# A change to a kernel

A Trainium2 kernel in Tile. Each change is traced through the code before it is run; then its result is given, and at the end why.

## The kernel

This version passes the check below.

~~~python
from contextlib import ExitStack
import concourse.bass as bass
import concourse.tile as tile
from concourse import mybir
from concourse._compat import with_exitstack
from concourse.masks import make_identity
FP = mybir.dt.float32
BF = mybir.dt.bfloat16
HF = mybir.dt.float16
AF = mybir.ActivationFunctionType
OP = mybir.AluOpType
AX = mybir.AxisListType
PSUM = bass.MemoryType.PSUM
P = 128
D = 256
KC = D // P
QB = 4
QW = QB * P
CW = 1024
FAR = -1.0e30
LOWEST = -3.0e38
EPS = 1e-5
@with_exitstack
def kernel_body(
    ctx: ExitStack,
    tc: tile.TileContext,
    x: bass.AP,
    adj: bass.AP,
    adjT: bass.AP,
    w0: bass.AP,
    a0: bass.AP,
    wq1: bass.AP,
    bq1: bass.AP,
    wk1: bass.AP,
    bk1: bass.AP,
    wv1: bass.AP,
    bv1: bass.AP,
    w2: bass.AP,
    a2: bass.AP,
    wq3T: bass.AP,
    wk3T: bass.AP,
    out: bass.AP,
):
    nc = tc.nc
    N = x.shape[0]
    NT = N // P
    NB = N // QW
    NCH = N // CW
    CT = CW // P
    const = ctx.enter_context(tc.tile_pool(name="const", bufs=1))
    feat = ctx.enter_context(tc.tile_pool(name="feat", bufs=1))
    ident = const.tile([P, P], FP, name="ident")
    make_identity(nc, ident)
    eps = const.tile([P, 1], FP, name="eps")
    nc.vector.memset(eps, EPS)
    X = feat.tile([P, NT, D + 1], FP, name="X")
    xv = x.rearrange("(t p) d -> p t d", p=P)
    for b in range(NB):
        nc.sync.dma_start(X[:, b * QB:(b + 1) * QB, :D], xv[:, b * QB:(b + 1) * QB, :])
    nc.vector.memset(X[:, :, D:], 1.0)
    stats = feat.tile([P, NT, 2], FP, name="stats")
    rstd = feat.tile([P, NT], FP, name="rstd")
    def load_w(pool, w, name):
        sb = pool.tile([P, KC, w.shape[1]], FP, name=name)
        nc.scalar.dma_start(sb, w.rearrange("(c p) f -> p c f", p=P))
        return sb
    def spread(pool, ap, dims, shape, name):
        sb = pool.tile(shape, FP, name=name)
        nc.scalar.dma_start(sb, bass.AP(tensor=ap.tensor, offset=ap.offset, ap=[[0, P]] + dims))
        return sb
    def transposed_block(sb, ps, b):
        xT = sb.tile([P, KC, QW], FP, name="xT")
        for c in range(KC):
            pt = ps.tile([P, QB, P], FP, name="px")
            for k in range(QB):
                nc.tensor.transpose(pt[:, k, :], X[:, b * QB + k, c * P:(c + 1) * P], ident)
            if c % 2:
                nc.scalar.copy(xT[:, c, :], pt.rearrange("p k i -> p (k i)"))
            else:
                nc.vector.tensor_copy(xT[:, c, :], pt.rearrange("p k i -> p (k i)"))
        return xT
    def row_stats(sb, y, t):
        st = sb.tile([P, 6], FP, name="bn")
        nc.vector.bn_stats(st, y)
        nc.vector.bn_aggr(stats[:, t, :], st)
    def finish_stats():
        nc.scalar.activation(rstd, stats[:, :, 1], AF.Sqrt, bias=eps)
        nc.vector.reciprocal(rstd, rstd)
    def normalise(y, t):
        nc.vector.tensor_scalar(y, y, stats[:, t, 0:1], rstd[:, t:t + 1], OP.subtract, OP.mult)
    def layernorm():
        finish_stats()
        for t in range(NT):
            normalise(X[:, t, :D], t)
    def weighted_sum(ps, sb, acc, z, V, h, d, H, c, n):
        g = n // P
        for s in range(CW // n):
            pt = ps.tile([P, g, P], FP, name="pz")
            j0 = c * CT + s * g
            for k in range(g):
                nc.tensor.transpose(pt[:, k, :], z[:, (j0 + k) * P:(j0 + k + 1) * P], ident)
            zT = sb.tile([P, g, P], FP, name="zT")
            if (c * (CW // n) + s) % 2:
                nc.scalar.copy(zT, pt)
            else:
                nc.vector.tensor_copy(zT, pt)
            for k in range(g):
                j = j0 + k
                nc.tensor.matmul(acc[:, h * d:(h + 1) * d], zT[:, k, :], V[:, j, h * d:(h + 1) * d],
                                 start=(h == 0 and j == 0), stop=(h == H - 1 and j == NT - 1),
                                 skip_group_check=True)
    def pipelined(units, first, pieces, second, last, lag):
        ready = []
        for u in units:
            first(u)
            for c in range(NCH):
                pieces(u, c)
                ready.append((u, c))
                if len(ready) > lag:
                    second(*ready.pop(0))
            last(u)
        for r in ready:
            second(*r)
    def additive_attention(w, a_src, a_dst, H, slope):
        d = D // H
        with ExitStack() as lay:
            keep = lay.enter_context(tc.tile_pool(name="ga_keep", bufs=1))
            Wh = keep.tile([P, NT, D], FP, name="Wh")
            src = keep.tile([P, NT, H], FP, name="src")
            dst = keep.tile([P, NT, H], FP, name="dst")
            dst_row = keep.tile([P, H, N], FP, name="dst_row")
            with tc.tile_pool(name="ga_w", bufs=1) as wp, \
                 tc.tile_pool(name="ga_in", bufs=2) as sb, \
                 tc.tile_pool(name="ga_ps", bufs=2, space=PSUM) as ps:
                w_sb = load_w(wp, w, "w_sb")
                src_w = spread(wp, *a_src, [P, H, d], "src_w")
                dst_w = spread(wp, *a_dst, [P, H, d], "dst_w")
                for b in range(NB):
                    xT = transposed_block(sb, ps, b)
                    for k in range(QB):
                        t = b * QB + k
                        pw = ps.tile([P, D], FP, name="pw")
                        for c in range(KC):
                            nc.tensor.matmul(pw, xT[:, c, k * P:(k + 1) * P], w_sb[:, c, :],
                                             start=(c == 0), stop=(c == KC - 1))
                        nc.scalar.copy(Wh[:, t, :], pw)
                        wh = Wh[:, t, :].rearrange("p (h d) -> p h d", h=H)
                        for vec, to in ((src_w, src), (dst_w, dst)):
                            prod = sb.tile([P, H, d], FP, name="prod")
                            nc.vector.tensor_tensor(prod, wh, vec, OP.mult)
                            nc.vector.tensor_reduce(to[:, t, :], prod, AX.X, OP.add)
                for h in range(H):
                    for c in range(NCH):
                        pb = ps.tile([P, CT, P], FP, name="pb")
                        for k in range(CT):
                            t = c * CT + k
                            nc.tensor.transpose(pb[:, k, :], dst[:, t, h:h + 1].to_broadcast([P, P]), ident)
                        nc.scalar.copy(dst_row[:, h, c * CW:(c + 1) * CW], pb.rearrange("p k i -> p (k i)"))
            zp = lay.enter_context(tc.tile_pool(name="ga_z", bufs=2))
            sb = lay.enter_context(tc.tile_pool(name="ga_sb", bufs=2))
            ps = lay.enter_context(tc.tile_pool(name="ga_pz", bufs=2, space=PSUM))
            pa = lay.enter_context(tc.tile_pool(name="ga_pa", bufs=2, space=PSUM))
            far, den, acc, z, sh = {}, {}, {}, {}, {}
            def first(u):
                t, h = u
                if h == 0:
                    far[t] = sb.tile([P, N], BF, name="far")
                    nc.gpsimd.dma_start(far[t], adj[t * P:(t + 1) * P, :], max_dma_last_dim=8192)
                    nc.vector.tensor_scalar(far[t], far[t], -1.0, -FAR, OP.add, OP.mult)
                    den[t] = sb.tile([P, H, NCH], FP, name="den")
                z[u] = zp.tile([P, N], FP, name="z")
                top = sb.tile([P, 1], FP, name="top")
                nc.vector.tensor_tensor_reduce(z[u], dst_row[:, h, :], far[t], 1.0, LOWEST,
                                               OP.add, OP.max, top)
                s = src[:, t, h:h + 1]
                e = sb.tile([P, 1], FP, name="e")
                nc.vector.tensor_add(e, top, s)
                m = sb.tile([P, 1], FP, name="m")
                nc.vector.scalar_tensor_tensor(m, e, slope, e, OP.mult, OP.max)
                hi = sb.tile([P, 1], FP, name="hi")
                nc.vector.tensor_sub(hi, s, m)
                lo = sb.tile([P, 1], FP, name="lo")
                nc.vector.scalar_tensor_tensor(lo, s, slope, m, OP.mult, OP.subtract)
                sh[u] = hi, lo
            def scores(u, c):
                hi, lo = sh[u]
                zc = z[u][:, c * CW:(c + 1) * CW]
                low = sb.tile([P, CW], FP, name="low")
                nc.scalar.activation(low, zc, AF.Identity, bias=lo, scale=slope)
                nc.vector.scalar_tensor_tensor(zc, zc, hi, low, OP.add, OP.max)
                nc.scalar.activation(zc, zc, AF.Exp, accum_out=den[u[0]][:, u[1], c:c + 1])
            def sums(u, c):
                t, h = u
                if h == 0 and c == 0:
                    acc[t] = pa.tile([P, D], FP, name="acc")
                weighted_sum(ps, sb, acc[t], z[u], Wh, h, d, H, c, CW)
                if h == H - 1 and c == NCH - 1:
                    rden = sb.tile([P, H], FP, name="rden")
                    nc.vector.tensor_reduce(rden, den[t], AX.X, OP.add)
                    nc.vector.reciprocal(rden, rden)
                    o = sb.tile([P, D], FP, name="o")
                    nc.vector.tensor_tensor(o.rearrange("p (h d) -> p h d", h=H),
                                            acc[t].rearrange("p (h d) -> p h d", h=H),
                                            rden.unsqueeze(2).to_broadcast([P, H, d]), OP.mult)
                    neg = sb.tile([P, D], FP, name="neg")
                    nc.vector.tensor_scalar_min(neg, o, 0.0)
                    nc.scalar.activation(neg, neg, AF.Exp)
                    nc.vector.tensor_scalar_max(o, o, 0.0)
                    nc.vector.scalar_tensor_tensor(o, neg, -1.0, o, OP.add, OP.add)
                    nc.vector.tensor_add(X[:, t, :D], X[:, t, :D], o)
                    row_stats(sb, X[:, t, :D], t)
            pipelined([(t, h) for t in range(NT) for h in range(H)], first, scores, sums, lambda u: None, 2)
            layernorm()
    def multi_head_attention():
        H = 4
        d = D // H
        HP = P // d
        with ExitStack() as lay:
            keep = lay.enter_context(tc.tile_pool(name="mh_keep", bufs=1))
            zp = lay.enter_context(tc.tile_pool(name="mh_z", bufs=3))
            sb = lay.enter_context(tc.tile_pool(name="mh_sb", bufs=2))
            kT = keep.tile([P, KC, N], FP, name="kT")
            V = keep.tile([P, NT, D], FP, name="V")
            wq_sb = load_w(keep, wq1, "wq_sb")
            bq_sb = keep.tile([P, KC], FP, name="bq_sb")
            nc.scalar.dma_start(bq_sb, bq1)
            qscale = d ** -0.5
            nc.vector.tensor_scalar_mul(bq_sb, bq_sb, qscale)
            with tc.tile_pool(name="mh_w", bufs=1) as wp, \
                 tc.tile_pool(name="mh_ps", bufs=2, space=PSUM) as ps:
                wk_sb = load_w(wp, wk1, "wk_sb")
                wv_sb = load_w(wp, wv1, "wv_sb")
                bk_sb = wp.tile([P, KC], FP, name="bk_sb")
                nc.scalar.dma_start(bk_sb, bk1)
                bv_sb = spread(wp, bv1, [[1, D]], [P, D], "bv_sb")
                for b in range(NB):
                    xT = transposed_block(sb, ps, b)
                    for o in range(KC):
                        pk = ps.tile([P, QW], FP, name="pk")
                        for c in range(KC):
                            nc.tensor.matmul(pk, wk_sb[:, c, o * P:(o + 1) * P], xT[:, c, :],
                                             start=(c == 0), stop=(c == KC - 1))
                        nc.scalar.activation(kT[:, o, b * QW:(b + 1) * QW], pk, AF.Identity,
                                             bias=bk_sb[:, o:o + 1])
                    for k in range(QB):
                        pv = ps.tile([P, D], FP, name="pv")
                        for c in range(KC):
                            nc.tensor.matmul(pv, xT[:, c, k * P:(k + 1) * P], wv_sb[:, c, :],
                                             start=(c == 0), stop=(c == KC - 1))
                        nc.vector.tensor_add(V[:, b * QB + k, :], pv, bv_sb)
            pq = lay.enter_context(tc.tile_pool(name="mh_pq", bufs=2, space=PSUM))
            ps = lay.enter_context(tc.tile_pool(name="mh_pz", bufs=2, space=PSUM))
            pa = lay.enter_context(tc.tile_pool(name="mh_pa", bufs=1, space=PSUM))
            px = lay.enter_context(tc.tile_pool(name="mh_px", bufs=1, space=PSUM))
            qT, far, den, acc, z, top = {}, {}, {}, {}, {}, {}
            def first(u):
                t, h = u
                b = t // QB
                if h == 0 and t % QB == 0:
                    xT = transposed_block(sb, px, b)
                    qT[b] = sb.tile([P, KC, QW], FP, name="qT")
                    for o in range(KC):
                        p = px.tile([P, QW], FP, name="px")
                        for c in range(KC):
                            nc.tensor.matmul(p, wq_sb[:, c, o * P:(o + 1) * P], xT[:, c, :],
                                             start=(c == 0), stop=(c == KC - 1))
                        nc.scalar.activation(qT[b][:, o, :], p, AF.Identity,
                                             bias=bq_sb[:, o:o + 1], scale=qscale)
                if h == 0:
                    far[t] = sb.tile([P, N], HF, name="far")
                    nc.gpsimd.dma_start(far[t], adjT[t * P:(t + 1) * P, :], max_dma_last_dim=8192)
                    nc.vector.tensor_scalar(far[t], far[t], -1.0, 10000.0, OP.add, OP.mult)
                    den[t] = sb.tile([P, H], FP, name="den")
                z[u] = zp.tile([P, N], FP, name="z")
                top[u] = sb.tile([P, NCH], FP, name="top")
            def scores(u, c):
                t, h = u
                r = slice((h % HP) * d, (h % HP + 1) * d)
                i = t % QB
                p = pq.tile([P, CW], FP, name="p")
                for s in range(CW // 512):
                    j = c * CW + s * 512
                    nc.tensor.matmul(p[:, s * 512:(s + 1) * 512], qT[t // QB][r, h // HP, i * P:(i + 1) * P],
                                     kT[r, h // HP, j:j + 512], start=True, stop=True)
                nc.vector.tensor_tensor_reduce(z[u][:, c * CW:(c + 1) * CW], p, far[t][:, c * CW:(c + 1) * CW],
                                               1.0, LOWEST, OP.add, OP.max, top[u][:, c:c + 1])
            def exps(u):
                t, h = u
                neg = sb.tile([P, 1], FP, name="neg")
                nc.vector.tensor_reduce(neg, top[u], AX.X, OP.max, negate=True)
                nc.scalar.activation(z[u], z[u], AF.Exp, bias=neg, accum_out=den[t][:, h:h + 1])
            def sums(u, c):
                t, h = u
                if h == 0 and c == 0:
                    acc[t] = pa.tile([P, D], FP, name="acc")
                weighted_sum(ps, sb, acc[t], z[u], V, h, d, H, c, 512)
                if h == H - 1 and c == NCH - 1:
                    rden = sb.tile([P, H], FP, name="rden")
                    nc.vector.reciprocal(rden, den[t])
                    o = sb.tile([P, D], FP, name="o")
                    nc.vector.tensor_tensor(o.rearrange("p (h d) -> p h d", h=H),
                                            acc[t].rearrange("p (h d) -> p h d", h=H),
                                            rden.unsqueeze(2).to_broadcast([P, H, d]), OP.mult)
                    nc.vector.tensor_add(X[:, t, :D], X[:, t, :D], o)
                    row_stats(sb, X[:, t, :D], t)
            pipelined([(t, h) for t in range(NT) for h in range(H)], first, scores, sums, exps, NCH + 1)
            layernorm()
    def cosine_attention():
        MJ = 8
        with ExitStack() as lay:
            keep = lay.enter_context(tc.tile_pool(name="co_keep", bufs=1))
            T = {n: keep.tile([P, N], FP, name=f"{n}T") for n in "qk"}
            Y = keep.tile([P, NT, D], FP, name="Y")
            with tc.tile_pool(name="co_w", bufs=1) as wp, \
                 tc.tile_pool(name="co_in", bufs=2) as sb, \
                 tc.tile_pool(name="co_ps", bufs=2, space=PSUM) as ps:
                w_sb = {"q": load_w(wp, wq3T, "wq3"), "k": load_w(wp, wk3T, "wk3")}
                rows = {n: wp.tile([P, NT, P], FP, name=f"{n}rows") for n in "qk"}
                norm = wp.tile([P, 2, NT], FP, name="norm")
                for b in range(NB):
                    xT = transposed_block(sb, ps, b)
                    for k in range(QB):
                        t = b * QB + k
                        for i, n in enumerate("qk"):
                            pr = ps.tile([P, P], FP, name="pr")
                            for c in range(KC):
                                nc.tensor.matmul(pr, xT[:, c, k * P:(k + 1) * P], w_sb[n][:, c, :],
                                                 start=(c == 0), stop=(c == KC - 1))
                            nc.vector.tensor_copy(rows[n][:, t, :], pr)
                            sq = sb.tile([P, P], FP, name="sq")
                            nc.scalar.activation(sq, pr, AF.Square, accum_out=norm[:, i, t:t + 1])
                nc.scalar.activation(norm, norm, AF.Sqrt)
                nc.vector.tensor_scalar_max(norm, norm, 1e-4)
                nc.vector.reciprocal(norm, norm)
                for i, n in enumerate("qk"):
                    for t in range(NT):
                        nc.vector.tensor_scalar_mul(rows[n][:, t, :], rows[n][:, t, :], norm[:, i, t:t + 1])
                    for b in range(NB):
                        pt = ps.tile([P, QB, P], FP, name="px")
                        for k in range(QB):
                            nc.tensor.transpose(pt[:, k, :], rows[n][:, b * QB + k, :], ident)
                        nc.scalar.copy(T[n][:, b * QW:(b + 1) * QW], pt.rearrange("p k i -> p (k i)"))
            sb = lay.enter_context(tc.tile_pool(name="co_sb", bufs=3))
            ps = lay.enter_context(tc.tile_pool(name="co_pz", bufs=3, space=PSUM))
            pa = lay.enter_context(tc.tile_pool(name="co_pa", bufs=1, space=PSUM))
            edges = adjT.rearrange("(t p) i -> p t i", p=P)
            mask, acc, prob = {}, {}, {}
            def weights(u):
                b, j = u
                cols = slice(b * QW, (b + 1) * QW)
                if j % MJ == 0:
                    mask[b, j // MJ] = sb.tile([P, MJ, QW], BF, name="mask")
                    nc.gpsimd.dma_start(mask[b, j // MJ], edges[:, j:j + MJ, cols])
                p = ps.tile([P, QW], FP, name="p")
                nc.tensor.matmul(p, T["q"][:, j * P:(j + 1) * P], T["k"][:, cols], start=True, stop=True)
                prob[u] = sb.tile([P, QW], FP, name="prob")
                nc.scalar.activation(prob[u], p, AF.Exp)
                nc.vector.tensor_tensor(prob[u], prob[u], mask[b, j // MJ][:, j % MJ, :], OP.mult)
            def sums(u):
                b, j = u
                if j == 0:
                    acc[b] = [pa.tile([P, D + 1], FP, name=f"acc{k}") for k in range(QB)]
                for k in range(QB):
                    nc.tensor.matmul(acc[b][k], prob[u][:, k * P:(k + 1) * P], X[:, j, :],
                                     start=(j == 0), stop=(j == NT - 1))
                if j < NT - 1:
                    return
                for k in range(QB):
                    t = b * QB + k
                    den = acc[b][k][:, D:]
                    some = sb.tile([P, 1], FP, name="some")
                    nc.vector.tensor_scalar(some, den, 0.0, None, OP.is_gt)
                    own = sb.tile([P, 1], FP, name="own")
                    nc.vector.tensor_scalar(own, some, -0.5, 2.0, OP.mult, OP.add)
                    safe = sb.tile([P, 1], FP, name="safe")
                    nc.vector.tensor_scalar(safe, some, -1.0, 1.0, OP.mult, OP.add)
                    nc.vector.tensor_add(safe, safe, den)
                    nc.vector.reciprocal(safe, safe)
                    half = sb.tile([P, 1], FP, name="half")
                    nc.vector.scalar_tensor_tensor(half, safe, 0.5, some, OP.mult, OP.mult)
                    nc.vector.tensor_scalar_mul(Y[:, t, :], X[:, t, :D], own)
                    nc.vector.scalar_tensor_tensor(Y[:, t, :], acc[b][k][:, :D], half, Y[:, t, :],
                                                   OP.mult, OP.add)
                    row_stats(sb, Y[:, t, :], t)
            units = [(b, j) for b in range(NB) for j in range(NT)]
            LAG = 2
            for i in range(len(units) + LAG):
                if i < len(units):
                    weights(units[i])
                if i >= LAG:
                    sums(units[i - LAG])
            finish_stats()
            ov = out.rearrange("(t p) d -> p t d", p=P)
            for b in range(NB):
                for k in range(QB):
                    normalise(Y[:, b * QB + k, :], b * QB + k)
                nc.sync.dma_start(ov[:, b * QB:(b + 1) * QB, :], Y[:, b * QB:(b + 1) * QB, :])
    d0 = a0.shape[1] // 2
    src0 = [[2 * d0, 4], [1, d0]]
    additive_attention(w0, (a0, src0), (a0[:, d0:], src0), 4, 0.2)
    multi_head_attention()
    additive_attention(w2, (a2, [[D, 1], [1, D]]), (a2[D:], [[D, 1], [1, D]]), 1, 0.01)
    cosine_attention()
def kernel(**inputs):
    import numpy as np
    import concourse.bacc as bacc
    from concourse.bass_utils import run_bass_kernel_spmd
    given = {name: np.asarray(a) for name, a in inputs.items()}
    arrays = {
        "x": given["x"],
        "adj": given["adj"],
        "adjT": given["adj"].T,
        "w0": given["L0_gnn_W"],
        "a0": given["L0_gnn_a"],
        "wq1": given["L1_gnn_Wq"],
        "bq1": given["L1_gnn_bq"].reshape(KC, P).T,
        "wk1": given["L1_gnn_Wk"],
        "bk1": given["L1_gnn_bk"].reshape(KC, P).T,
        "wv1": given["L1_gnn_Wv"],
        "bv1": given["L1_gnn_bv"],
        "w2": given["L2_gnn_W"],
        "a2": given["L2_gnn_a"].reshape(2 * D),
        "wq3T": given["L3_gnn_Wq"].T,
        "wk3T": given["L3_gnn_Wk"].T,
    }
    arrays = {f"in_{name}": np.ascontiguousarray(a) for name, a in arrays.items()}
    nc = bacc.Bacc("TRN2", target_bir_lowering=False, num_devices=1)
    args = [nc.dram_tensor(name, a.shape, mybir.dt.from_np(a.dtype), kind="ExternalInput").ap()
            for name, a in arrays.items()]
    out = nc.dram_tensor("out", arrays["in_x"].shape, FP, kind="ExternalOutput").ap()
    with tile.TileContext(nc) as tc:
        kernel_body(tc, *args, out)
    return run_bass_kernel_spmd(nc, [arrays], core_ids=[0]).results[0]["out"]
~~~

## The check

Each version is built for the chip and then run in the instruction-level simulator with its race detector on. The run must end, and the outputs must be finite and agree with the reference within bounds. A version can fail by a data race, a semaphore race, a deadlock, NaN or inf, wrong values, a read of memory that it has not written, or a refusal by the build. The simulator fills memory that was never written with NaN and refuses most reads of bytes that still belong to an earlier tile. Tile gives a tile its slot at its first write; tiles of one tag take their slots in the order in which the code first writes them, while other ready work may be reordered; a deadlock over slots is found when the kernel is built. The race detector takes semaphore waits and drains, with what follows from them, as order. Queue order serves between TensorE's matmuls and transposes, except in the row-tile case below; on another engine it does not order a compute instruction's write after an earlier compute instruction's read, whatever the distance. It also counts as data races, when nothing orders them, two engines on one PSUM bank and 32-partition quadrant, reads included; two matmuls from different row tiles of one tiling mode into one bank and quadrant; and two Pool instructions in which different Q7 cores both read or both write the same 16 partitions, the cores being counted from each operand's start partition. A wait on an engine's compute instruction covers its earlier compute instructions. Most reads of SBUF or PSUM bytes last written under another tensor's name are refused, padding included.

## Change 1, to the kernel above

~~~diff
--- before.py
+++ after.py
@@ -6,7 +6,7 @@
 from concourse.masks import make_identity
 FP = mybir.dt.float32
 BF = mybir.dt.bfloat16
-HF = mybir.dt.float16
+I32 = mybir.dt.int32
 AF = mybir.ActivationFunctionType
 OP = mybir.AluOpType
 AX = mybir.AxisListType
@@ -20,6 +20,7 @@
 FAR = -1.0e30
 LOWEST = -3.0e38
 EPS = 1e-5
+ROOM = 60.0
 @with_exitstack
 def kernel_body(
     ctx: ExitStack,
@@ -214,96 +215,142 @@
     def multi_head_attention():
         H = 4
         d = D // H
-        HP = P // d
+        MJ = 4
         with ExitStack() as lay:
             keep = lay.enter_context(tc.tile_pool(name="mh_keep", bufs=1))
-            zp = lay.enter_context(tc.tile_pool(name="mh_z", bufs=3))
-            sb = lay.enter_context(tc.tile_pool(name="mh_sb", bufs=2))
             kT = keep.tile([P, KC, N], FP, name="kT")
+            qT = keep.tile([P, KC, N], FP, name="qT")
             V = keep.tile([P, NT, D], FP, name="V")
-            wq_sb = load_w(keep, wq1, "wq_sb")
-            bq_sb = keep.tile([P, KC], FP, name="bq_sb")
-            nc.scalar.dma_start(bq_sb, bq1)
+            ones = keep.tile([P, P], FP, name="ones")
+            nc.vector.memset(ones, 1.0)
+            shift = keep.tile([P, 1], FP, name="shift")
             qscale = d ** -0.5
-            nc.vector.tensor_scalar_mul(bq_sb, bq_sb, qscale)
             with tc.tile_pool(name="mh_w", bufs=1) as wp, \
+                 tc.tile_pool(name="mh_in", bufs=2) as sb, \
                  tc.tile_pool(name="mh_ps", bufs=2, space=PSUM) as ps:
-                wk_sb = load_w(wp, wk1, "wk_sb")
-                wv_sb = load_w(wp, wv1, "wv_sb")
-                bk_sb = wp.tile([P, KC], FP, name="bk_sb")
-                nc.scalar.dma_start(bk_sb, bk1)
+                w_sb = {n: load_w(wp, w, f"w{n}_sb") for n, w in (("q", wq1), ("k", wk1), ("v", wv1))}
+                b_sb = {}
+                for n, bias in (("q", bq1), ("k", bk1)):
+                    b_sb[n] = wp.tile([P, KC], FP, name=f"b{n}_sb")
+                    nc.scalar.dma_start(b_sb[n], bias)
+                nc.vector.tensor_scalar_mul(b_sb["q"], b_sb["q"], qscale)
                 bv_sb = spread(wp, bv1, [[1, D]], [P, D], "bv_sb")
+                big = {n: wp.tile([P, NB, KC], FP, name=f"{n}big") for n in "qk"}
                 for b in range(NB):
                     xT = transposed_block(sb, ps, b)
-                    for o in range(KC):
-                        pk = ps.tile([P, QW], FP, name="pk")
-                        for c in range(KC):
-                            nc.tensor.matmul(pk, wk_sb[:, c, o * P:(o + 1) * P], xT[:, c, :],
-                                             start=(c == 0), stop=(c == KC - 1))
-                        nc.scalar.activation(kT[:, o, b * QW:(b + 1) * QW], pk, AF.Identity,
-                                             bias=bk_sb[:, o:o + 1])
+                    for n, to, scale in (("k", kT, 1.0), ("q", qT, qscale)):
+                        for o in range(KC):
+                            pk = ps.tile([P, QW], FP, name="pk")
+                            for c in range(KC):
+                                nc.tensor.matmul(pk, w_sb[n][:, c, o * P:(o + 1) * P], xT[:, c, :],
+                                                 start=(c == 0), stop=(c == KC - 1))
+                            part = to[:, o, b * QW:(b + 1) * QW]
+                            nc.scalar.activation(part, pk, AF.Identity, bias=b_sb[n][:, o:o + 1], scale=scale)
+                            nc.vector.tensor_reduce(big[n][:, b, o:o + 1], part, AX.X, OP.max,
+                                                    apply_absolute_value=True)
                     for k in range(QB):
                         pv = ps.tile([P, D], FP, name="pv")
                         for c in range(KC):
-                            nc.tensor.matmul(pv, xT[:, c, k * P:(k + 1) * P], wv_sb[:, c, :],
+                            nc.tensor.matmul(pv, xT[:, c, k * P:(k + 1) * P], w_sb["v"][:, c, :],
                                              start=(c == 0), stop=(c == KC - 1))
                         nc.vector.tensor_add(V[:, b * QB + k, :], pv, bv_sb)
-            pq = lay.enter_context(tc.tile_pool(name="mh_pq", bufs=2, space=PSUM))
-            ps = lay.enter_context(tc.tile_pool(name="mh_pz", bufs=2, space=PSUM))
+                top = {}
+                for n in "qk":
+                    top[n] = wp.tile([P, KC], FP, name=f"{n}top")
+                    nc.vector.tensor_reduce(top[n], big[n].rearrange("p b o -> p o b"), AX.X, OP.max)
+                nc.vector.tensor_tensor(top["q"], top["q"], top["k"], OP.mult)
+                most = wp.tile([P, KC * KC], FP, name="most")
+                for r in range(KC):
+                    half = slice(r * d, (r + 1) * d)
+                    pm = ps.tile([P, KC], FP, name="pk")
+                    nc.tensor.matmul(pm, ones[half, :], top["q"][half, :], start=True, stop=True)
+                    nc.vector.tensor_copy(most[:, r * KC:(r + 1) * KC], pm)
+                nc.vector.tensor_reduce(shift, most, AX.X, OP.max)
+                nc.vector.tensor_scalar(shift, shift, -1.0, ROOM, OP.mult, OP.add)
+                nc.vector.tensor_scalar_min(shift, shift, 0.0)
+            sb = lay.enter_context(tc.tile_pool(name="mh_sb", bufs=4))
+            mp = lay.enter_context(tc.tile_pool(name="mh_mask", bufs=3))
+            ap = lay.enter_context(tc.tile_pool(name="mh_acc", bufs=1))
+            dp = lay.enter_context(tc.tile_pool(name="mh_den", bufs=2))
+            ps = lay.enter_context(tc.tile_pool(name="mh_pz", bufs=3, space=PSUM))
             pa = lay.enter_context(tc.tile_pool(name="mh_pa", bufs=1, space=PSUM))
-            px = lay.enter_context(tc.tile_pool(name="mh_px", bufs=1, space=PSUM))
-            qT, far, den, acc, z, top = {}, {}, {}, {}, {}, {}
-            def first(u):
-                t, h = u
-                b = t // QB
-                if h == 0 and t % QB == 0:
-                    xT = transposed_block(sb, px, b)
-                    qT[b] = sb.tile([P, KC, QW], FP, name="qT")
-                    for o in range(KC):
-                        p = px.tile([P, QW], FP, name="px")
-                        for c in range(KC):
-                            nc.tensor.matmul(p, wq_sb[:, c, o * P:(o + 1) * P], xT[:, c, :],
-                                             start=(c == 0), stop=(c == KC - 1))
-                        nc.scalar.activation(qT[b][:, o, :], p, AF.Identity,
-                                             bias=bq_sb[:, o:o + 1], scale=qscale)
-                if h == 0:
-                    far[t] = sb.tile([P, N], HF, name="far")
-                    nc.gpsimd.dma_start(far[t], adjT[t * P:(t + 1) * P, :], max_dma_last_dim=8192)
-                    nc.vector.tensor_scalar(far[t], far[t], -1.0, 10000.0, OP.add, OP.mult)
-                    den[t] = sb.tile([P, H], FP, name="den")
-                z[u] = zp.tile([P, N], FP, name="z")
-                top[u] = sb.tile([P, NCH], FP, name="top")
-            def scores(u, c):
-                t, h = u
-                r = slice((h % HP) * d, (h % HP + 1) * d)
-                i = t % QB
-                p = pq.tile([P, CW], FP, name="p")
-                for s in range(CW // 512):
-                    j = c * CW + s * 512
-                    nc.tensor.matmul(p[:, s * 512:(s + 1) * 512], qT[t // QB][r, h // HP, i * P:(i + 1) * P],
-                                     kT[r, h // HP, j:j + 512], start=True, stop=True)
-                nc.vector.tensor_tensor_reduce(z[u][:, c * CW:(c + 1) * CW], p, far[t][:, c * CW:(c + 1) * CW],
-                                               1.0, LOWEST, OP.add, OP.max, top[u][:, c:c + 1])
-            def exps(u):
-                t, h = u
-                neg = sb.tile([P, 1], FP, name="neg")
-                nc.vector.tensor_reduce(neg, top[u], AX.X, OP.max, negate=True)
-                nc.scalar.activation(z[u], z[u], AF.Exp, bias=neg, accum_out=den[t][:, h:h + 1])
-            def sums(u, c):
-                t, h = u
-                if h == 0 and c == 0:
-                    acc[t] = pa.tile([P, D], FP, name="acc")
-                weighted_sum(ps, sb, acc[t], z[u], V, h, d, H, c, 512)
-                if h == H - 1 and c == NCH - 1:
-                    rden = sb.tile([P, H], FP, name="rden")
-                    nc.vector.reciprocal(rden, den[t])
-                    o = sb.tile([P, D], FP, name="o")
-                    nc.vector.tensor_tensor(o.rearrange("p (h d) -> p h d", h=H),
-                                            acc[t].rearrange("p (h d) -> p h d", h=H),
-                                            rden.unsqueeze(2).to_broadcast([P, H, d]), OP.mult)
-                    nc.vector.tensor_add(X[:, t, :D], X[:, t, :D], o)
-                    row_stats(sb, X[:, t, :D], t)
-            pipelined([(t, h) for t in range(NT) for h in range(H)], first, scores, sums, exps, NCH + 1)
+            edges = adj.rearrange("(t p) i -> p t i", p=P)
+            mask, acc, prob, den = {}, {}, {}, {}
+            def weights(u):
+                b, j = u
+                cols = slice(b * QW, (b + 1) * QW)
+                m = b, j // MJ
+                if j % MJ == 0:
+                    mask[m] = mp.tile([P, MJ, QW], I32, name="mask")
+                    nc.sync.dma_start(mask[m], edges[:, j:j + MJ, cols])
+                if j == 0:
+                    den[b] = dp.tile([P, 3, KC * QW], FP, name="den")
+                for c in range(KC):
+                    p = ps.tile([P, KC, QW], FP, name="p")
+                    for r in range(KC):
+                        half = slice(r * d, (r + 1) * d)
+                        nc.tensor.matmul(p[:, r, :], kT[half, c, j * P:(j + 1) * P], qT[half, c, cols],
+                                         start=True, stop=True)
+                    nc.scalar.activation(p, p, AF.Exp, bias=shift)
+                    z = prob[b, j, c] = sb.tile([P, KC, QW], FP, name="prob")
+                    nc.vector.tensor_tensor(z, p, mask[m][:, j % MJ, :].unsqueeze(1).to_broadcast([P, KC, QW]),
+                                            OP.mult)
+                    part, eng = (0, nc.gpsimd) if c == 0 else (2, nc.gpsimd) if j % 4 == 3 else (1, nc.vector)
+                    to = den[b][:, part, :]
+                    flat = z.rearrange("p r i -> p (r i)")
+                    if j == 0 or (part == 2 and j == 3):
+                        eng.tensor_copy(to, flat)
+                    else:
+                        eng.tensor_tensor(to, to, flat, OP.add)
+            def sums(u):
+                b, j = u
+                if j == 0:
+                    acc[b] = pa.tile([P, KC, QW], FP, name="acc")
+                for c in range(KC):
+                    for r in range(KC):
+                        h = KC * c + r
+                        nc.tensor.matmul(acc[b][r * d:(r + 1) * d, c, :], V[:, j, h * d:(h + 1) * d],
+                                         prob[b, j, c][:, r, :], start=(j == 0), stop=(j == NT - 1))
+                if j == NT - 1:
+                    s = acc[b, "sb"] = ap.tile([P, KC, QW], FP, name="accS")
+                    nc.scalar.copy(s[:, 0, :], acc[b][:, 0, :])
+                    nc.vector.tensor_copy(s[:, 1, :], acc[b][:, 1, :])
+            def outputs(b):
+                s = acc[b, "sb"]
+                pd = ps.tile([P, QB, H], FP, name="p")
+                for k in range(QB):
+                    for h in range(H):
+                        lo = (h % KC) * QW + k * P
+                        parts = (0,) if h < KC else (1, 2)
+                        for n in parts:
+                            nc.tensor.matmul(pd[:, k, h:h + 1], den[b][:, n, lo:lo + P], ones[:, 0:1],
+                                             start=(n == parts[0]), stop=(n == parts[-1]))
+                rden = ap.tile([P, QB, H], FP, name="rden")
+                nc.vector.reciprocal(rden, pd)
+                po = ps.tile([P, QB, D], FP, name="p")
+                for k in range(QB):
+                    for c in range(KC):
+                        nc.tensor.transpose(po[:, k, c * P:(c + 1) * P], s[:, c, k * P:(k + 1) * P], ident)
+                o = ap.tile([P, QB, D], FP, name="o")
+                nc.vector.tensor_tensor(o.rearrange("p k (h d) -> p (k h) d", h=H),
+                                        po.rearrange("p k (h d) -> p (k h) d", h=H),
+                                        rden.rearrange("p k h -> p (k h)").unsqueeze(2).to_broadcast([P, QB * H, d]),
+                                        OP.mult)
+                y = X[:, b * QB:(b + 1) * QB, :D]
+                nc.vector.tensor_tensor(y, y, o, OP.add)
+                for k in range(QB):
+                    row_stats(sb, X[:, b * QB + k, :D], b * QB + k)
+            units = [(b, j) for b in range(NB) for j in range(NT)]
+            LAG = 1
+            for i in range(len(units) + LAG):
+                if i < len(units):
+                    weights(units[i])
+                if i >= LAG:
+                    u = units[i - LAG]
+                    sums(u)
+                    if u[1] == 1 and u[0]:
+                        outputs(u[0] - 1)
+            outputs(NB - 1)
             layernorm()
     def cosine_attention():
         MJ = 8
~~~

### Trace

1. Diff, hunk by hunk.
 - Constants: `HF` is removed; `I32` and `ROOM = 60.0` are added.
 - Keep pool: `qT` becomes a full [P, KC, N] tile; `ones` and `shift` are new.
 - Projection loop: it serves q and k with PSUM tag "pk"; `big` collects absolute maxima.
 - Bound: `top`, `most` and two `pm` matmuls (tag "pk") lead to `shift`.
 - Pools: "mh_sb" 4, "mh_mask" 3, "mh_acc" 1, "mh_den" 2, PSUM "mh_pz" 3, "mh_pa" 1.
 - `weights`: transposed scores, Exp in PSUM, int32 mask product, sums into `den` on Pool and Vector.
 - `sums`: accumulates transposed output in `acc`, then copies to `accS`.
 - `outputs`: denominators `pd`, transposes `po`, residual, row statistics. The driving loop has LAG = 1.

2. Names. `HF` was used only by the removed `far`. `pipelined` and `weighted_sum` stay for the additive layers. The local pool `ap` shadows nothing used there, since `spread` has its own parameter. No dangling name is left.

3. SBUF space. N is not printed. The additive layer keeps `dst_row` of H*N*4 bytes, and N = 8192 would make it alone 128 KiB beside X at 64 KiB and Wh at 64 KiB, so N is at most 4096 for the passing code. At 4096, NT = 32:
 - X 32896, stats 256, rstd 128, ident 512, eps 32: 33824.
 - kT, qT and V 3 × 32768 = 98304, ones 512, shift 32: 132672.
 - prob 4 × 4096 and bn 4 × 32: 149184.
 - mask 3 × 8192: 173760. accS 4096, o 4096, rden 64: 182016. den 2 × 12288: 206592.
 The Trainium skill gives about 208 KiB usable. About 6,200 bytes remain.

4. PSUM space. Projection: tags px, pk and pv at 2 slots of one bank make 6 banks. Main: `p` is 2 × 512 × 4 = 4096 bytes, two banks, three slots, so 6; `acc` takes 2. Total 8. `po` [P, 4, 256] is also 4096 bytes and `pd` is smaller. Exactly full, and it fits.

5. Mask orientation. The old code put queries on partitions with `adjT[t rows]`, whose value is adj[key, query]. The new scores are `kT[half, c, j...]` stationary and `qT[half, c, cols]` moving, so the partition is the key and the column the query. `edges = adj.rearrange(...)` gives adj[key, query]. They agree.
 `nc.sync.dma_start(mask[m], ...)` is on a HWDGE queue, where a cast is not allowed. It holds only if adj is int32. The input's dtype is not printed; this stays open as a small build risk.

6. Heads. Old: rows (h % 2)*64, chunk h // 2. New: `h = KC * c + r`. The same pairing. `V[:, j, h*d:...]` matches, and row r*64+dd of chunk c transposes to feature h*64+dd.

7. Row tiles. Do the two halves meet in one bank? `p[:, 0, :]` from rows 0-63 fills the slot's first bank, `p[:, 1, :]` from rows 64-127 the second. For every trip the bank follows r. Reuse of a slot waits for Exp and the Vector product. The two `pm` tiles have K = 64 at partitions 0 and 64, but each has its own slot. No conflict on a bank.

8. Accumulation flags in `acc`. r=0 writes partitions 0-63, r=1 64-127, of bank c. As the Trainium skill's PSUM page states, a start clears bits only in the bank × quadrants written, so r=1's start at j=0 leaves r=0's bits alone. Starts at j=0 and stop at j=31 are right per group. `skip_group_check` is absent; each open group has its own quadrants, so a check by zero region finds nothing. The group check is not printed.

9. Exp in place: `activation(p, p, ...)` reads and writes fp32 PSUM, which is legal on ScalarE. The product has one PSUM input, an int32 SBUF input and fp32 SBUF output; the engine converts integers. ACT then DVE on the same banks have a data dependence. Pool touches only `z` and `den`, both SBUF.

10. `den` by trips. j=0: c=0 Pool copies part 0; c=1 Vector copies part 1. j=1,2: adds to 0 and 1. j=3: c=1 on Pool copies part 2, the first write. j=7 adds to it; j=31 adds to it. Every part is written before it is read. Pool operands start at partition 0, so each core keeps to its own partitions.

11. `pd`. Heads 0, 1 read part 0 at lo = 0 or 512 plus k*128; heads 2, 3 read parts 1 and 2. Each group is start then stop on one column, consecutively. Could a later start slip between n=1 and n=2 while Pool finishes part 2, clearing the bit? TensorE writes to one bank of a tile keep queue order under Tile, so n=2 adds while its bit is set. All 16 columns are written before `reciprocal(rden, pd)`.

12. Slots and lag. weights(0) takes prob slots 0, 1; weights(1) takes 2, 3; sums(0) frees 0, 1 before weights(2) needs them. A middle trip repeats this. Masks need at most two groups live of three. At a block's end, sums(b,31) writes `accS`; it comes after weights(b+1,0). The next `acc` first write waits for the two copies. outputs(b) comes after sums(b+1,1), so `den[b]` and `den[b+1]` fill two slots; den[b+2] starts much later. outputs(NB-1) closes the last. `p` slots are freed without help from later code, so no cycle.

13. Softmax shift. `big` holds per-feature |k| and scaled |q| maxima; `ones[half]` sums the products over 64 features for both chunks, giving a bound on each head's |score| on every partition. shift = min(0, 60 - bound), so exp stays at or below e^60 ≈ 1e26, and 4096 of them sum below 1e30. No overflow. Underflow needs score + shift below about -87. With layernormed X and weights near 1/16, |q|, |k| maxima near 3.8 give a bound near 3.8²/8*64 ≈ 115 and shift near -55; ordinary scores of a few units stay normal. Much larger weights would zero `den`.

14. Empty column of adj. The old -10000 gave a plain softmax; the new sum is 0, the reciprocal inf, and 0 * inf is NaN. This needs a query without any key. The graph is not printed; self loops or fair density exclude it. `cosine_attention` guards such a case, which does not show it occurs.

15. The reading of X in `outputs` is safe: q, k and V were all formed before. `y` with row step 257 matches `o`. `row_stats` follows the addition.

16. Weighing. Nothing in the ordering, the banks or the flags fails. What is left is data: zero denominators (NaN), and adj's dtype (build). The riskiest new access is the two-row-tile write of `p`, closed by `p[:, r, :]` giving each row tile its own bank. The forecast is a pass, with NaN as the next possibility.

Verdict before the run: it passes the check (chance of passing: 74 in 100).

### Result

The version passed the check. It also gave the right result on a Trainium2 chip.

## Why change 1 passed

A near version deadlocked:

~~~text
DeadlockException: Deadlock detected!
Tile mask_15858 (needed by I-15859, InstDMACopy from kernel.py::284) is waiting for a slot of tag 'mask' (without tag= or offset=, a tile's tag is its name) of pool 'mh_mask' (bufs=3); all of that tag's slots are held by mask_15580, mask_15710, mask_15784.
Tile den_15582 (needed by I-15589, InstTensorCopy from kernel.py::301) is waiting for a slot of tag 'den' (without tag= or offset=, a tile's tag is its name) of pool 'mh_acc' (bufs=1); all of that tag's slots are held by den_14992.
[cut]
~~~

From that version to this one:

~~~diff
--- before.py
+++ after.py
@@ -269,7 +269,8 @@
                 nc.vector.tensor_scalar(shift, shift, -1.0, ROOM, OP.mult, OP.add)
                 nc.vector.tensor_scalar_min(shift, shift, 0.0)
-            sb = lay.enter_context(tc.tile_pool(name="mh_sb", bufs=3))
+            sb = lay.enter_context(tc.tile_pool(name="mh_sb", bufs=4))
             mp = lay.enter_context(tc.tile_pool(name="mh_mask", bufs=3))
             ap = lay.enter_context(tc.tile_pool(name="mh_acc", bufs=1))
+            dp = lay.enter_context(tc.tile_pool(name="mh_den", bufs=2))
             ps = lay.enter_context(tc.tile_pool(name="mh_pz", bufs=3, space=PSUM))
             pa = lay.enter_context(tc.tile_pool(name="mh_pa", bufs=1, space=PSUM))
@@ -284,5 +285,5 @@
                     nc.sync.dma_start(mask[m], edges[:, j:j + MJ, cols])
                 if j == 0:
-                    den[b] = ap.tile([P, 3, KC * QW], FP, name="den")
+                    den[b] = dp.tile([P, 3, KC * QW], FP, name="den")
                 for c in range(KC):
                     p = ps.tile([P, KC, QW], FP, name="p")
~~~

The weakest place is the life of `den`. The driver calls `outputs(u[0] - 1)` only after `sums` of (b, 1), so `weights` of (b, 0) has already asked for `den[b]` while the matmuls on `den[b - 1]` are still ahead. `dp = ...bufs=2` gives both a slot; `den[b + 1]` first needs one long after `outputs(b - 1)`.

The near version took `den` from `mh_acc` with one slot. Its message says so: `den_15582`, needed by a Tensor copy, waits while `den_14992` holds the only slot. The rest of the cycle is likely this: the undone `den` copies keep the new block's `prob` tiles, the next products get no slot, their `p` tiles stay held, and `pd`, written later under the same tag, cannot come. Without `pd`, `den_14992` is never released. The blocked `mask` would follow from the same stall.

The rule is Tile's: slots at first write, in code order within a tag. The rise of `mh_sb` from 3 to 4 lets two units of two `prob` tiles exist before `sums` frees any. Whether 3 with two `den` slots would also deadlock is not run. PSUM stays safe because `p[:, r, :]` puts each row tile in its own bank.

The trace in hindsight. The forecast was right. Step 12 decided it: it places `outputs(b)` after `sums` of (b+1, 1) and counts two live `den` tiles against two slots, and four `prob` tiles against four. Step 3 recounts to 206592 bytes at N = 4096. Steps 5 and 14 rested on inputs not printed, the dtype of `adj` and a key for every query; the pass settles both for these inputs only. Step 8 left the group check open, and the simulator accepted the groups. The size of the scores in step 13 was a guess at the data; the simulator and chip results settle it for this case.

To carry over. When a consumer is delayed past the start of the next block, count for each tag the earlier tiles whose last use comes after the next tile's first write, add that next tile, and compare the sum with the pool's `bufs`.
